# A change to a kernel

A Trainium2 kernel in raw Bass. Each change is traced through the code before it is run; then its result is given, and at the end why.

## The kernel

This version passes the check below. Parts that the changes do not touch are left out, as marked.

~~~python
from contextlib import ExitStack
import concourse.bass as bass
from concourse import mybir
F32 = mybir.dt.float32
F32R = mybir.dt.float32r
BF16 = mybir.dt.bfloat16
I32 = mybir.dt.int32
U32 = mybir.dt.uint32
ALU = mybir.AluOpType
ACT = mybir.ActivationFunctionType
AX_X = mybir.AxisListType.X
P = 128
def adaln_block(nc, x, attn_wT, ln_gamma, ln_beta, beta_ch, router_w, router_b, w1, b1, w2, b2, cT, wmod, out):
    B, S, D = x.shape
    E, _, F = w1.shape
    TOKENS = B * S
    KD = D // P
    KF = F // P
    TILES = TOKENS // P
    TG = 2
    GT = TG * P
    GROUPS = TILES // TG
    GPB = S // GT
    XFIRST = 8
    EPS = 1e-5
    TOPK = 2
    CAP = -((-12 * TOKENS * TOPK) // (10 * E))
    ET = -(-CAP // P)
    J = TOPK * TILES
    LAST_COLS = CAP + CAP % 2 - (ET - 1) * P
    CHUNKS = [(0, 2, 2 * P), (7, 3, 2 * P + LAST_COLS), (2, 3, 3 * P), (5, 2, 2 * P)]
    NCH = len(CHUNKS)
    SPARE = 1
    TILES_BEFORE = [sum(n for _, n, _ in CHUNKS[:c]) for c in range(NCH + 1)]
    assert TILES_BEFORE[-1] == ET
# ... lines 36 to 47 stand in the diff
            return keep.enter_context(nc.semaphore(name))
        def sb(name, shape, dt=F32, stack=keep):
            return stack.enter_context(nc.sbuf_tensor(name, shape, dt))
# ... lines 51 to 58 stand in the diff
        b1c = sb("b1c", [P, E, KF])
# ... lines 60 to 65 stand in the diff
        wraw = sb("wraw", [P, 4, KD, D], F32, early)
        wos = sb("wos", [P, KD, D], F32, early)
        wm = sb("wm", [P, KD, 6 * D], F32, early)
        modr = sb("modr", [B, 4, D], F32, early)
# ... lines 70 to 72 left out
        early.close()
# ... lines 74 to 77 left out
        sa_ = ExitStack()
        zeros = sb("zeros", [P, 256], F32, sa_)
# ... lines 80 to 117 left out
        x1 = two("x1_", [P, TG, D])
        h2 = two("h2_", [P, TG, D])
        h2T = two("h2T", [P, KD, GT])
        sa_.close()
        sr = ExitStack()
        rt = {n: sb(f"rt_{n}", [P, TILES, E], F32, sr) for n in ("eq1", "sc1", "oh1", "lg2", "eq2", "sc2", "oh2")}
        rm = {n: sb(f"rm_{n}", [P, TILES], F32, sr) for n in ("m1", "i1", "m2", "i2", "dl", "ex", "se")}
        OH = sb("OH", [P, J, E], BF16, sr)
        csum = sb("csum", [P, J, E], F32, sr)
        posa = sb("posa", [P, J, E], F32, sr)
        posb = sb("posb", [P, J, E], F32, sr)
        posc = sb("posc", [P, J, E], F32, sr)
        ohe = sb("ohe", [P, J, E], F32, sr)
        onesj = sb("onesj", [P, J], F32, sr)
        pos = sb("pos", [P, J], F32, sr)
        e10 = sb("e10", [P, J], F32, sr)
        kept = sb("kept", [P, J], F32, sr)
        posi = sb("posi", [P, J], I32, sr)
        hii = sb("hii", [P, J], I32, sr)
        loi = sb("loi", [P, J], I32, sr)
        lof = sb("lof", [P, J], F32, sr)
        hif = sb("hif", [P, J], F32, sr)
        colf = sb("colf", [P, J], F32, sr)
        coff = sb("coff", [P, J], F32, sr)
        col = sb("col", [P, J], F32, sr)
        ioi = sb("ioi", [P, P], I32, sr)
        io = sb("io", [P, P], F32, sr)
        eio = sb("eio", [P, E], F32, sr)
        erank = sb("erank", [P, E], F32, sr)
        pci = sb("pci", [P, 1], I32, sr)
        pcol = sb("pcol", [P, 1], F32, sr)
        jp1 = sb("jp1", [P, J], F32, sr)
        before = sb("before", [P, P], BF16, sr)
        onesb = sb("onesb", [P, P], BF16, sr)
        NC = E * ET
        JC = 16
        ohlo = sb("ohlo", [P, J, P], BF16, sr)
# ... lines 155 to 181 stand in the diff
        s_modrest_in = sem("mod_rest_in")
        s_beta = sem("beta_in")
        s_small = sem("small_inputs_in")
        s_modout = sem("mod_rows_out")
        s_mb = sem("mod_broadcast_in")
# ... lines 187 to 199 stand in the diff
            "attn_w_hi", "attn_w_lo", "wo_scaled_lo", "wo_hi", "zero_tile", "w1_hi", "w1_lo", "w2_hi", "w2_lo"))
        s_st = {n: sem(f"stats_{n}") for n in "xyh"}
        s_mv = {n: sem(f"meanvar_{n}") for n in "xyh"}
        s_rs = {n: sem(f"rstd_{n}") for n in "xyh"}
        (s_xn, s_xT, s_h32, s_hhi, s_hlo, s_v, s_q, s_g, s_state, s_y, s_gate, s_yT, s_yn, s_ynT, s_z, s_zg, s_zghi,
         s_zglo, s_o, s_x1, s_xn2, s_h2m, s_h2, s_h2T, s_h2Ts, s_lg, s_lgs) = (sem(n) for n in (
            "xn", "xT", "h32", "h_hi", "h_lo", "v_psum", "q_psum", "g_psum", "state", "y", "gate", "yT", "yn", "ynT",
            "z", "zg", "zg_hi", "zg_lo", "o_psum", "x1", "xn2", "h2_scaled", "h2", "h2T_psum", "h2T", "logits_psum",
            "logits"))
        s_go = sem("constants_ready")
        s_tick = sem("waits_held")
        s_modt, s_rc, s_dl, s_ohd, s_cs, s_ybz = (sem(n) for n in (
            "mod_parts", "routing_constants", "logit_delta", "chosen_experts", "tile_sums", "y_tile_cleared"))
        (s_rv, s_exp, s_cnt, s_oh, s_ohp, s_ohj, s_slots, s_idx) = (sem(n) for n in (
            "routing_steps", "exp_delta", "counts_psum", "onehots", "onehots_p", "onehots_j", "slots_psum", "index_tables"))
# ... lines 215 to 221 stand in the diff
        def hold(eng):
            eng.sem_inc(s_tick, 1)
        def f32(ap):
            return ap.bitcast(F32)
        def product(eng, dst, terms, done=None):
            n = len(terms)
            for i, (lh, ll, rh, rl) in enumerate(terms):
# ... lines 229 to 233 left out
        def sweep(eng, step):
            for s in range(-2, 4):
                step(s, s % 2)
            with eng.Fori(2, GROUPS // 2 - 1) as i:
                step(2 * i, 0)
                step(2 * i + 1, 1)
            for s in range(GROUPS - 2, GROUPS + 3):
                step(s, s % 2)
        def has(g):
            return not isinstance(g, int) or 0 <= g < GROUPS
        def stats(eng, n, g, r, src):
            hold(eng)
# ... lines 246 to 253 left out
        def rstd(eng, n, g, r):
            eng.wait_ge(s_mv[n], TG * g + TG)
            hold(eng)
            eng.tensor_scalar(ve[n][r][:], mv[n][r][:, :, 1], EPS, None, ALU.add).then_inc(s_rs[n], 1)
            eng.tensor_scalar(nm[n][r][:], mv[n][r][:, :, 0], -1.0, None, ALU.mult).then_inc(s_rs[n], 1)
            eng.wait_ge(s_rs[n], RSN[n] * g + 2)
            eng.tensor_tensor(rs[n][r][:], ve[n][r][:], neghalf[:], ALU.pow).then_inc(s_rs[n], 1)
            if n != "h":
                eng.wait_ge(s_rs[n], RSN[n] * g + 3)
                eng.tensor_tensor(nr[n][r][:], nm[n][r][:], rs[n][r][:], ALU.mult).then_inc(s_rs[n], 1)
        BX, BV, BQ, BG, BY, BN, BO, BH = range(8)
        def bank(b):
            return psum[:, b, :].rearrange("p (k n) -> p k n", k=2)
        block = keep.enter_context(nc.Block())
        @block.sync
        def _(sp):
            def load_x(g, r):
                need(sp, s_x[r], 16 * (g // 2))
                sp.dma_start(X[:, bass.ds(TG * g, TG), :], x_t[:, bass.ds(TG * g, TG), :]).then_inc(s_x[r], 16)
            load_x(0, 0)
            load_x(1, 1)
            sp.dma_start(wraw[:], attn_wT).then_inc(s_attnw, 16)
            for dst, src in ((gcol, ln_gamma), (bcol, ln_beta), (rw, router_w), (rb, router_b.partition_broadcast(P)),
                             (b1c, b1)):
                sp.dma_start(dst[:], src).then_inc(s_small, 16)
            for g in range(2, XFIRST):
                load_x(g, g % 2)
            sp.wait_ge(s_modrow, 4)
            sp.dma_start(mod_dram, modr[:].rearrange("b j d -> b (j d)")).then_inc(s_modout, 16)
            sp.wait_ge(s_modout, 16)
            mod_rows = mod_dram.rearrange("b (j d) -> b j d", j=4)
            sp.dma_start(MB[:], mod_rows[:, 0:3, :].partition_broadcast(P)).then_inc(s_mb, 16)
            sp.dma_start(GB[:], mod_rows[:, 3, :].partition_broadcast(P)).then_inc(s_mb, 16)
            with sp.Fori(XFIRST // 2, GROUPS // 2) as i:
# ... lines 288 to 310 stand in the diff
                sp.dma_start(W1raw[:], w1[e].rearrange("(k p) f -> p k f", p=P)).then_inc(s_w1, 16)
                sp.wait_ge(s_w2hi, KD * e)
                sp.wait_ge(s_w2lo, KD * e)
# ... lines 314 to 330 stand in the diff
            pool.memset(ident[:], 0.0).then_inc(s_pc, 1)
            pool.wait_ge(s_pc, 1)
            pool.affine_select(out=ident[:], in_=ident[:], compare_op=ALU.not_equal, fill=1.0, base=0,
                               pattern=[[-1, P]], channel_multiplier=1).then_inc(s_pc, 1)
# ... lines 335 to 340 left out
            for k in range(KD):
                pool.tensor_scalar(lamt[:, k, :], zeros[:, 0:GT], lam[:, k:k + 1], 0.0, ALU.add, ALU.add)\
                    .then_inc(s_lamt, 1)
            def scale_wo(b):
                if b == 0:
                    pool.wait_ge(s_attnw, 16)
                    pool.wait_ge(s_mb, 32)
                need(pool, s_wohi, b)
                for k in range(KD):
                    pool.tensor_tensor(wos[:, k, :], wraw[:, 3, k, :], MB[:, b, 0, :], ALU.mult).then_inc(s_wo, 1)
# ... lines 351 to 366 left out
            def step(s, r):
                g, q = s - 2, r
                if has(g):
# ... lines 370 to 373 left out
                    for t in range(TG):
                        pool.tensor_scalar(xn2[q][:, t, :], x1[q][:, t, :], nm["h"][q][:, t:t + 1],
                                           rs["h"][q][:, t:t + 1], ALU.add, ALU.mult).then_inc(s_xn2, 1)
                    if isinstance(g, int) and g == 0:
                        pool.wait_ge(s_mb, 16 * 2)
                    b = g // GPB
                    pool.wait_ge(s_xn2, TG * g + TG)
                    for t in range(TG):
                        pool.tensor_tensor(xn2[q][:, t, :], xn2[q][:, t, :], MB[:, b, 2, :], ALU.mult)\
                            .then_inc(s_h2m, 1)
                    need(pool, s_h2T, g - 1)
                    need(pool, s_h2out[q], 16 * (g // 2))
                    pool.wait_ge(s_h2m, TG * g + TG)
                    for t in range(TG):
                        pool.tensor_tensor(h2[q][:, t, :], xn2[q][:, t, :], MB[:, b, 1, :], ALU.add)\
# ... lines 389 to 395 left out
                if isinstance(s, int) and 0 <= s < B:
                    scale_wo(s)
                if isinstance(s, int) and GROUPS - 2 <= s < GROUPS + 2:
                    split_first(s - (GROUPS - 2))
            sweep(pool, step)
            pool.wait_ge(s_rv, 1)
            pool.iota(ioi[:], pattern=[[1, P]], base=0, channel_multiplier=0).then_inc(s_rc, 1)
            pool.iota(pci[:], pattern=[[0, 1]], base=0, channel_multiplier=1).then_inc(s_rc, 1)
# ... lines 404 to 419 stand in the diff
                pool.tensor_tensor(ohcp[:, js, 1, :], oheq[:, js, :],
                                   jp1[:, js].unsqueeze(2).broadcast_to([P, JC, NC]), ALU.mult).then_inc(s_ohj, 1)
            pool.wait_ge(s_idx, 1)
# ... lines 423 to 444 stand in the diff
                    t = t0 + i
# ... lines 446 to 480 stand in the diff
            act.dma_start(lamraw[:], beta_ch).then_inc(s_beta, 16)
            act.dma_start(ct[:], cT).then_inc(s_mod_in, 16)
            act.dma_start(wm[:, :, 0:2 * D], wmod_k[:, :, 0:2 * D]).then_inc(s_mod_in, 16)
            act.dma_start(wm[:, :, 2 * D:], wmod_k[:, :, 2 * D:]).then_inc(s_modrest_in, 16)
# ... lines 485 to 489 left out
            for w in range(3):
                act.activation(whi[:, w], wraw[:, w], ACT.Copy).then_inc(s_whi, 1)
            def step(s, r):
                q = 1 - r
                g = s + 1
                if has(g):
                    act.wait_ge(s_rs["x"], RSN["x"] * (g + 1))
                    need(act, s_xT, g - 1)
                    hold(act)
                    for t in range(TG):
                        act.activation(xn[q][:, t, :], X[:, TG * g + t, :], ACT.Identity, bias=nr["x"][q][:, t:t + 1],
                                       scale=rs["x"][q][:, t:t + 1]).then_inc(s_xn, 1)
                g = s - 1
                if has(g):
                    act.wait_ge(s_ynT, g + 1)
                    need(act, s_zg, g - 1)
                    if isinstance(g, int) and g == 0:
                        act.wait_ge(s_small, 16 * 5)
                    for k in range(KD):
                        act.activation(z[q][:, k, :], bank(BN)[:, k, :], ACT.Identity, bias=bcol[:, k:k + 1],
                                       scale=gcol[:, k:k + 1]).then_inc(s_z, 1)
# ... lines 511 to 516 left out
                if has(g):
                    act.wait_ge(s_zg, g + 1)
                    need(act, s_o, g - 1)
                    act.activation(zghi[q][:], zg[q][:], ACT.Copy).then_inc(s_zghi, 1)
                g = s + 1
                if has(g):
# ... lines 523 to 534 left out
                    act.activation(hhi[q][:], h32[q][:], ACT.Copy).then_inc(s_hhi, 1)
                g = s
                if has(g):
                    act.wait_ge(s_rs["y"], RSN["y"] * (g + 1))
                    need(act, s_ynT, g - 1)
                    for t in range(TG):
                        act.activation(yn[r][:, t, :], bank(BY)[:, t, :], ACT.Identity, bias=nr["y"][r][:, t:t + 1],
                                       scale=rs["y"][r][:, t:t + 1]).then_inc(s_yn, 1)
                g = s - 2
                if has(g):
                    act.wait_ge(s_h2T, g + 1)
                    need(act, s_lg, g - 1)
                    act.activation(h2T[r][:], bank(BH), ACT.Copy).then_inc(s_h2Ts, 1)
                if isinstance(s, int) and 0 <= s < B:
                    act.wait_ge(s_wo, 3 * s + 2)
                    act.activation(wohi[:, s], wos[:], ACT.Copy).then_inc(s_wohi, 1)
                if isinstance(s, int) and GROUPS - 2 <= s < GROUPS + 2:
                    i = s - (GROUPS - 2)
                    if i < KD:
                        act.wait_ge(s_w1, 16)
                        act.activation(W1hi[:, i, :], W1raw[:, i, :], ACT.Copy).then_inc(s_w1hi, 1)
                    else:
                        half = slice((i - KD) * KF // 2, (i - KD + 1) * KF // 2)
                        act.wait_ge(s_w2, 16)
                        act.activation(W2hi[:, half, :], W2raw[:, half, :], ACT.Copy).then_inc(s_w2hi, 1)
# ... lines 560 to 566 stand in the diff
                act.activation(ohcp[:, js, 0, :], oheq[:, js, :], ACT.Copy, scale=pcol[:, 0:1]).then_inc(s_ohp, 1)
            def rows_hi(e, c):
                _, _, n = CHUNKS[c]
                q = NCH * e + c
                act.wait_ge(s_tr, q + 1)
                need(act, s_w1ps, KF * (q - 1))
                for k in range(KD):
                    act.activation(hThi[c % 2][:, k, 0:n], psum[:, 6 + k, 0:n], ACT.Copy).then_inc(s_thi, 1)
            def expert(e, first, last):
                for c in range(NCH):
                    _, _, n = CHUNKS[c]
                    q = NCH * e + c
                    for m in range(KF):
                        act.wait_ge(s_w1ps, KF * q + m + 1)
                        need(act, s_glo, KF * q + m + 1 - NG)
                        hold(act)
                        act.activation(g32[m % NG][:, 0:n], psum[:, m % 4, 0:n], ACT.Gelu_apprx_tanh,
                                       bias=b1c[:, e, m:m + 1]).then_inc(s_gelu, 1)
                    if c == NCH - 1 and not last:
                        act.wait_ge(s_w1, 16 * (e + 2))
                        act.wait_ge(s_w1ps, KF * NCH * (e + 1))
                        for k in range(KD):
                            act.activation(W1hi[:, k, :], W1raw[:, k, :], ACT.Copy).then_inc(s_w1hi, 1)
                    if c + 1 < NCH:
                        rows_hi(e, c + 1)
                    elif not last:
                        rows_hi(e + 1, 0)
                    if c == 0 and not first:
                        act.wait_ge(s_w2, 16 * (e + 1))
                        act.wait_ge(s_w2ps, ET * e)
                        for k in range(2):
                            half = slice(k * KF // 2, (k + 1) * KF // 2)
                            act.activation(W2hi[:, half, :], W2raw[:, half, :], ACT.Copy).then_inc(s_w2hi, 1)
            act.wait_ge(s_idx, 1)
            rows_hi(0, 0)
            expert(0, True, False)
# ... lines 603 to 634 stand in the diff
                pe.wait_ge(s_sct, 1)
                for j in range(2):
                    for m in range(KD):
                        for k in range(KD):
                            mm = pe.matmul(psum[:, BG, (j * KD + m) * B:(j * KD + m + 1) * B],
# ... lines 640 to 642 left out
            def mod_rows():
                pe.wait_ge(s_modrest_in, 16)
                for b, n in ((BO, 1), (BH, 2)):
                    for k in range(KD):
                        mm = pe.matmul(psum[0:B, b, :], sct[:, k, :], wm[:, k, n * 512:(n + 1) * 512],
# ... lines 648 to 652 left out
            def turn(dst, src, r):
                for k in range(KD):
                    for t in range(TG):
                        last = pe.transpose(dst[:, k, t * P:(t + 1) * P], src[:, t, k * P:(k + 1) * P], ident[:])
                return last
            def project(w, g, r, done, dst):
                for m in range(KD):
                    ms = slice(m * P, (m + 1) * P)
                    product(pe, dst[:, m, :], [(whi[:, w, k, ms], wlo[:, w, k, ms], hhi[r][:, k, :], hlo[r][:, k, :])
                                               for k in range(KD)], done if m == KD - 1 else None)
            def step(s, r):
# ... lines 664 to 676 left out
                if has(g):
                    pe.wait_ge(s_h2Ts, g + 1)
                    need(pe, s_lgs, g)
                    pe.wait_ge(s_h32, KD * (min(g + 4, GROUPS) if isinstance(g, int) else g + 4))
# ... lines 681 to 704 left out
                if has(g):
                    b = g // GPB
                    pe.wait_ge(s_zghi, g + 1)
                    pe.wait_ge(s_zglo, g + 1)
                    if isinstance(g, int) and g == 0:
                        pe.wait_ge(s_modrow, 4)
                    need(pe, s_x1, g)
                    if isinstance(g, int):
                        pe.wait_ge(s_wo, 3 * min(g // GPB + 1, B))
                    else:
                        pe.wait_ge(s_wo, 3 * B)
                    for t in range(TG):
                        ts = slice(t * P, (t + 1) * P)
                        product(pe, bank(BO)[:, t, :], [(zghi[q][:, k, ts], zglo[q][:, k, ts], wohi[:, b, k, :],
                                                         wolo[:, b, k, :]) for k in range(KD)],
                                s_o if t == TG - 1 else None)
                g = s - 2
                if has(g):
                    pe.wait_ge(s_h2, TG * (g + 1))
                    need(pe, s_h2Ts, g)
# ... lines 725 to 731 stand in the diff
            for n in range(J // JC):
                pe.wait_ge(s_oh, 2 * n + 2)
                pe.wait_ge(s_ohp, n + 1)
                pe.wait_ge(s_ohj, n + 1)
                for j in range(n * JC, n * JC + JC):
                    mm = pe.matmul(psum[:, 2, 0:2 * NC], ohlo[:, j, :], ohcp[:, j].rearrange("p a c -> p (a c)"),
                                   start=(j == 0), stop=(j == J - 1))
            mm.then_inc(s_slots, 1)
            def rows(e, c):
                t0, n, _ = CHUNKS[c]
                q = NCH * e + c
                pe.wait_ge(s_gat[c], 16 * n * (e + 1))
                need(pe, s_thi, KD * q)
                need(pe, s_tlo, KD * q)
                for k in range(KD):
                    for i in range(n):
                        tr = pe.transpose(psum[:, 6 + k, i * P:(i + 1) * P], xg[:, t0 + i, k * P:(k + 1) * P], ident[:])
                tr.then_inc(s_tr, 1)
            def up(e, c, held):
                _, _, n = CHUNKS[c]
                q, r = NCH * e + c, c % 2
# ... lines 753 to 756 left out
                def hidden(w1_product):
                    for m in range(KF):
                        need(pe, s_gelu, KF * q + m + 1 - 4)
                        w1_product(psum[:, m % 4, 0:n], slice(m * P, (m + 1) * P))
# ... lines 761 to 768 left out
                else:
                    with pe.If(held > CHUNKS[c][0] * P):
# ... lines 771 to 773 left out
            def down(e, c, held=None):
                t0, nt, n = CHUNKS[c]
                q, r = NCH * e + c, c % 2
                pe.wait_ge(s_glo, KF * (q + 1))
                pe.wait_ge(s_w2hi, 2 * (e + 1))
                pe.wait_ge(s_w2lo, 2 * (e + 1))
                for i in range(nt):
# ... lines 781 to 787 stand in the diff
                                          for m in range(KF)], s_w2ps)
                    if c != SPARE:
                        full()
                    else:
                        with pe.If(held > (t0 + i) * P):
# ... lines 793 to 796 left out
            def expert(e, first, last):
                held = pe.value_load(load[0:1, bass.ds(e, 1)], min_val=0, max_val=TOPK * TOKENS)
                for c in range(NCH):
                    up(e, c, held)
                    if c + 1 < NCH:
                        rows(e, c + 1)
                    elif not last:
# ... lines 804 to 806 left out
                    elif not first:
                        down(e - 1, NCH - 1)
# ... lines 809 to 811 left out
            with pe.Fori(1, E - 1) as e:
# ... lines 813 to 816 left out
        def _(v):
            def mod_rows():
                v.wait_ge(s_modps, 1)
                for j, n in ((0, BO), (3, BH)):
# ... lines 821 to 823 left out
                    v.tensor_scalar(sgn[:, i, :], src, 0.0, 2.0, ALU.is_ge, ALU.mult).then_inc(s_modt, 1)
                v.tensor_copy(modr[:, 1, :], psum[0:B, BO, D:2 * D]).then_inc(s_modrow, 1)
                v.tensor_scalar(modr[:, 2, :], psum[0:B, BH, 0:D], 1.0, None, ALU.add).then_inc(s_modrow, 1)
# ... lines 827 to 832 left out
                for i, j in ((0, 0), (1, 3)):
                    v.scalar_tensor_tensor(out=modr[:, j, :], in0=sgn[:, i, :], scalar=1.0, in1=mag[:, i, :],
                                           op0=ALU.subtract, op1=ALU.mult).then_inc(s_modrow, 1)
            def mod_columns():
# ... lines 837 to 839 left out
                v.tensor_scalar(modc[:, 1], mc[:, 1], 1.0, None, ALU.add).then_inc(s_modc, 1)
# ... lines 841 to 844 left out
            def step(s, r):
# ... lines 846 to 854 left out
                if has(g):
# ... lines 856 to 860 left out
                    for k in range(KD):
# ... lines 862 to 870 left out
                        v.tensor_tensor_scan(state[:, k, r * GT:(r + 1) * GT], lamt[:, k, :], bank(BV)[:, k, :],
                                             init, ALU.mult, ALU.add).then_inc(s_state, 1)
# ... lines 873 to 875 left out
                    v.tensor_tensor(ysb[r][:], bank(BQ), state[:, :, r * GT:(r + 1) * GT], ALU.mult).then_inc(s_y, 1)
                g = s - 3
                if has(g):
                    v.wait_ge(s_lg, g + 1)
                    v.tensor_tensor(LG[:, bass.ds(TG * g, TG), :],
                                    psum[:, BX, 0:TG * E].rearrange("p (t e) -> p t e", t=TG),
                                    rb[:].unsqueeze(1).broadcast_to([P, TG, E]), ALU.add).then_inc(s_lgs, 1)
                g = s - 1
                if has(g):
# ... lines 885 to 887 left out
                    v.tensor_tensor(zg[q][:], z[q][:], gate[q][:], ALU.mult).then_inc(s_zg, 1)
# ... lines 889 to 902 left out
                if isinstance(s, int) and s == -1:
                    mod_rows()
                g = s - 1
                if has(g):
                    v.wait_ge(s_o, g + 1)
                    need(v, s_x1c[q], 16 * (g // 2))
                    need(v, s_xn2, TG * (g - 1))
                    v.tensor_tensor(x1[q][:], X[:, bass.ds(TG * g, TG), :], bank(BO), ALU.add).then_inc(s_x1, 1)
                    v.wait_ge(s_x1, g + 1)
                    stats(v, "h", g, q, [x1[q][:, t, :] for t in range(TG)])
            sweep(v, step)
            chain = [0]
            def link(ins):
                ins.then_inc(s_rv, 1)
                chain[0] += 1
                v.wait_ge(s_rv, chain[0])
            def over_e(ap):
                return ap.unsqueeze(2).broadcast_to([P, ap.shape[1], E])
# ... lines 921 to 931 stand in the diff
                                                op0=ALU.mult, op1=ALU.add))
                    link(v.tensor_reduce(rm["m2"][:], rt["lg2"][:], AX_X, ALU.max))
                    v.tensor_tensor(rm["dl"][:], rm["m2"][:], rm["m1"][:], ALU.subtract).then_inc(s_dl, 1)
                link(v.tensor_tensor(rt["eq" + n][:], lg, over_e(rm["m" + n][:]), ALU.is_equal))
                link(v.tensor_tensor(rt["sc" + n][:], rt["eq" + n][:], erank[:].unsqueeze(1).broadcast_to([P, TILES, E]),
                                     ALU.mult))
                link(v.tensor_reduce(rm["i" + n][:], rt["sc" + n][:], AX_X, ALU.max))
                link(v.tensor_tensor(rt["oh" + n][:], rt["sc" + n][:], over_e(rm["i" + n][:]), ALU.is_equal))
                k = int(n) - 1
                v.tensor_copy(OH[:, k * TILES:(k + 1) * TILES, :], rt["oh" + n][:]).then_inc(s_ohd, 1)
            v.wait_ge(s_ohd, 2)
            link(v.tensor_tensor(ohe[:], OH[:], eio[:].unsqueeze(1).broadcast_to([P, J, E]), ALU.mult))
# ... lines 944 to 951 stand in the diff
                v.tensor_tensor_scan(csum[:, :, e], onesj[:], tot[:, :, e], 0.0, ALU.mult, ALU.add).then_inc(s_cs, 1)
            v.wait_ge(s_cs, E)
            link(v.tensor_tensor(posa[:], psum[:, 0, :].rearrange("p (j e) -> p j e", e=E), csum[:], ALU.add))
            link(v.tensor_copy(load[:], csum[:, J - 1, :]))
            link(v.tensor_tensor(posb[:], posa[:], tot, ALU.subtract))
            link(v.tensor_tensor(posc[:], posb[:], OH[:], ALU.mult))
            link(v.tensor_reduce(pos[:], posc[:], AX_X, ALU.add))
            link(v.tensor_copy(posi[:], pos[:]))
            link(v.tensor_scalar(hii[:], posi[:], 7, None, ALU.arith_shift_right))
            link(v.tensor_scalar(loi[:], posi[:], P - 1, None, ALU.bitwise_and))
            link(v.tensor_copy(hif[:], hii[:]))
            link(v.tensor_copy(lof[:], loi[:]))
            link(v.tensor_scalar(kept[:], pos[:], float(CAP), -4.0 * NC, ALU.is_lt, ALU.mult))
            link(v.tensor_tensor(colf[:], hif[:], e10[:], ALU.add))
            link(v.tensor_tensor(coff[:], colf[:], kept[:], ALU.add))
            link(v.tensor_scalar(col[:], coff[:], 4.0 * NC, None, ALU.add))
            for n in range(J // JC):
                js = slice(n * JC, n * JC + JC)
                v.tensor_tensor(oheq[:, js, :], io[:, 0:NC].unsqueeze(1).broadcast_to([P, JC, NC]),
                                col[:, js].unsqueeze(2).broadcast_to([P, JC, NC]), ALU.is_equal).then_inc(s_oh, 1)
                v.tensor_tensor(ohlo[:, js, :], io[:].unsqueeze(1).broadcast_to([P, JC, P]),
                                lof[:, js].unsqueeze(2).broadcast_to([P, JC, P]), ALU.is_equal).then_inc(s_oh, 1)
            v.wait_ge(s_slots, 1)
            link(v.tensor_copy(tabp[:], psum[:, 2, 0:2 * NC]))
            link(v.tensor_scalar(tabj[:], tabp[:, NC:2 * NC], -1.0, float(P), ALU.add, ALU.mult))
# ... lines 977 to 984 stand in the diff
                q = NCH * e + c
                v.wait_ge(s_thi, KD * (q + 1))
                need(v, s_w1ps, KF * (q - 1))
                for k in range(KD):
                    v.tensor_tensor(hTlo[c % 2][:, k, 0:n], psum[:, 6 + k, 0:n], f32(hThi[c % 2][:, k, 0:n]),
# ... lines 990 to 1002 stand in the diff
                    q, r = NCH * e + c, c % 2
                    need(v, s_w2ps, ET * e + TILES_BEFORE[c - 1] if c >= 1 else ET * (e - 1) + TILES_BEFORE[NCH - 1])
                    for m in range(KF):
# ... lines 1006 to 1010 left out
                    if c == NCH - 1 and not last:
# ... lines 1012 to 1015 left out
                    if c + 1 < NCH:
                        rows_lo(e, c + 1)
                    elif not last:
# ... lines 1019 to 1021 left out
                    elif not first:
                        outputs(e - 1, NCH - 1)
                    if c == 0 and not first:
                        for k in range(2):
                            half = slice(k * KF // 2, (k + 1) * KF // 2)
# ... lines 1027 to 1032 left out
            rows_lo(0, 0)
            expert(0, True, False)
            expert(1, False, False)
            with v.Fori(2, E - 1) as e:
# ... lines 1037 to 1068 stand in the diff
    from concourse import mybir as _mybir
    from concourse.bass_utils import run_bass_kernel_spmd as _run
    a = {k: _np.asarray(v) for k, v in inputs.items()}
    D = a["L0_attn_x"].shape[-1]
# ... lines 1073 to 1076 left out
    E, F = a["L0_ffn_b1"].shape
    arrays = {
        "x": a["L0_attn_x"],
        "attn_wT": _np.stack([rows_by_chunk(a["L0_attn_W" + n].T) for n in "qvgo"], axis=1),
        "ln_gamma": a["L0_attn_ln_gamma"].reshape(K, P).T,
        "ln_beta": a["L0_attn_ln_beta"].reshape(K, P).T,
        "beta_ch": _np.repeat(a["L0_attn_beta"], D // heads).reshape(K, P).T,
# ... lines 1084 to 1089 left out
        "cT": rows_by_chunk(a["L0_c"].T),
# ... lines 1091 to 1094 left out
    for name in arrays:
        arrays[name] = _np.ascontiguousarray(arrays[name])
        args[name] = nc.dram_tensor(name, arrays[name].shape, _mybir.dt.from_np(arrays[name].dtype),
                                    kind="ExternalInput").ap()
# ... lines 1099 to 1102 left out
~~~

## The check

Each version is built for the chip and then run in the instruction-level simulator with its race detector on. The run must end, and the outputs must be finite and agree with the reference within bounds. A version can fail by a data race, a semaphore race, a deadlock, NaN or inf, wrong values, a read of memory that it has not written, or a refusal by the build. The simulator fills memory that was never written with NaN and refuses most reads of bytes that still belong to an earlier tile.

## Change 1, to the kernel above

~~~diff
--- before.py
+++ after.py
@@ -36,12 +36,12 @@
     MAXC = [max(CHUNKS[c][2] for c in range(NCH) if c % 2 == r) for r in range(2)]
     NEG = -3.0e38
     x_t = x.rearrange("b (t p) d -> p (b t) d", p=P)
-    out_t = out.rearrange("b (t p) d -> p (b t) d", p=P)
-    h2_dram = nc.dram_tensor("h2_rows", [TOKENS, D], F32, kind="Internal").ap()
-    y_dram = nc.dram_tensor("y_rows", [TOPK * TOKENS, D], F32, kind="Internal").ap()
+    DR = 2 * D + 2
+    rows_dram = nc.dram_tensor("token_rows", [TOKENS, DR], F32, kind="Internal").ap()
+    acc_dram = nc.dram_tensor("acc_rows", [TOKENS + ET * P, D], F32, kind="Internal").ap()
     mod_dram = nc.dram_tensor("mod_rows", [B, 4 * D], F32, kind="Internal").ap()
-    h2_t = h2_dram.rearrange("(t p) d -> p t d", p=P)
-    y_t = y_dram.rearrange("(t p) d -> p t d", p=P)
+    rows_t = rows_dram.rearrange("(t p) d -> p t d", p=P)
+    acc_t = acc_dram.rearrange("(t p) d -> p t d", p=P)
     keep = ExitStack()
     with keep:
         def sem(name):
@@ -51,8 +51,7 @@
         psum = keep.enter_context(nc.psum_tensor("psum", [P, 8, 512], F32))
         X = sb("X", [P, TILES, D])
         LG = sb("LG", [P, TILES, E])
-        gate1 = sb("gate1", [P, TILES])
-        gate2 = sb("gate2", [P, TILES])
+        gates = sb("gates", [P, TILES, TOPK])
         GB = sb("GB", [P, B, D])
         W1raw = sb("W1raw", [P, KD, F])
         W2raw = sb("W2raw", [P, KF, D])
@@ -60,6 +59,7 @@
         b2r = sb("b2r", [P, E, D])
         ident = sb("ident", [P, P])
         load = sb("load", [P, E], I32)
+        choice = sb("choice", [P, E, ET, TOPK])
         gidx = sb("gidx", [P, E, ET], I32)
         sidx = sb("sidx", [P, E, ET], I32)
         early = ExitStack()
@@ -155,27 +155,26 @@
         oheq = sb("oheq", [P, J, NC], BF16, sr)
         ohcp = sb("ohcp", [P, J, 2, NC], BF16, sr)
         tabp = sb("tabp", [P, 2 * NC], F32, sr)
-        tabj, tabv, tabe, tabs = (sb(n, [P, NC], F32, sr) for n in ("tabj", "tabv", "tabe", "tabs"))
+        tabj, tabv, tabe, tabo, tabg, tabs, spare = (sb(n, [P, NC], F32, sr) for n in (
+            "tabj", "tabv", "tabe", "tabo", "tabg", "tabs", "spare"))
+        sparei = sb("sparei", [P, NC], I32, sr)
         tabi = sb("tabi", [P, NC], I32, sr)
         sr.close()
         sf = ExitStack()
-        xg = sb("xg", [P, ET, D], F32, sf)
+        xg = sb("xg", [P, ET, DR], F32, sf)
         hThi = [sb(f"hThi{r}", [P, KD, MAXC[r]], F32R, sf) for r in range(2)]
         hTlo = [sb(f"hTlo{r}", [P, KD, MAXC[r]], F32R, sf) for r in range(2)]
         ghi = [sb(f"ghi{r}", [P, KF, MAXC[r]], F32R, sf) for r in range(2)]
         glo = [sb(f"glo{r}", [P, KF, MAXC[r]], F32R, sf) for r in range(2)]
         NG = 4
         g32 = [sb(f"g32_{r}", [P, max(MAXC)], F32, sf) for r in range(NG)]
+        yu = [sb(f"yu{r}", [P, D], F32, sf) for r in range(2)]
         yb = sb("yb", [P, ET, D], F32, sf)
+        gp = sb("gp", [P, ET, TOPK], F32, sf)
+        gs = sb("gs", [P, ET], F32, sf)
         gcur = sb("gcur", [P, ET], I32, sf)
         scur = sb("scur", [P, ET], I32, sf)
         sf.close()
-        sl = ExitStack()
-        NT = 4
-        def pair(name):
-            return [sb(f"{name}{r}", [P, NT, D], F32, sl) for r in range(2)]
-        y0, y1, yg, ys, yw, yo = (pair(n) for n in ("y0_", "y1_", "yg_", "ys_", "yw_", "yo_"))
-        sl.close()
         s_x = [sem(f"x_in{r}") for r in range(2)]
         s_attnw = sem("attn_weights_in")
         s_mod_in = sem("mod_inputs_in")
@@ -187,13 +186,14 @@
         s_w1 = sem("w1_in")
         s_w2 = sem("w2_in")
         s_b2 = sem("b2_in")
-        s_zero = sem("y_rows_zeroed")
+        s_zero = sem("spare_rows_zeroed")
+        s_gbout = sem("gb_rows_out")
+        s_gateout = sem("gates_out")
         s_h2out = [sem(f"h2_out{r}") for r in range(2)]
-        s_x1c = [sem(f"x1_kept{r}") for r in range(2)]
+        s_x1c = [sem(f"x1_out{r}") for r in range(2)]
         s_gat = [sem(f"gathered{c}") for c in range(NCH)]
         s_sca = [sem(f"scattered{c}") for c in range(NCH)]
-        s_yin = [sem(f"y_in{r}") for r in range(2)]
-        s_out = [sem(f"out{r}") for r in range(2)]
+        s_out = sem("out")
         (s_pc, s_sct, s_modps, s_modcps, s_modrow, s_modc, s_lam, s_lamt, s_whi, s_wlo, s_wo, s_wohi, s_zeros,
          s_w1hi, s_w1lo, s_w2hi, s_w2lo) = (sem(n) for n in (
             "pool_constants", "silu_c", "mod_rows_psum", "mod_cols_psum", "mod_rows", "mod_cols", "decay", "decay_tile",
@@ -215,7 +215,7 @@
         (s_tr, s_thi, s_tlo, s_w1ps, s_gelu, s_ghi, s_glo, s_w2ps, s_yb, s_gcur, s_scur) = (sem(n) for n in (
             "rowsT_psum", "rowsT_hi", "rowsT_lo", "w1_psum", "gelu", "gelu_hi", "gelu_lo", "w2_psum", "y_tile",
             "gather_indices", "scatter_indices"))
-        (s_yg, s_ys, s_yw, s_yo) = (sem(n) for n in ("y0_gated", "y_sum", "y_scaled", "out_tile"))
+        s_gates, s_gp, s_gs, s_yu = (sem(n) for n in ("gates", "slot_gate_parts", "slot_gates", "y_with_b2"))
         def need(eng, s, count):
             if not isinstance(count, int) or count > 0:
                 eng.wait_ge(s, count)
@@ -288,23 +288,27 @@
                 load_x(2 * i, 0)
                 load_x(2 * i + 1, 1)
             sp.wait_ge(s_zeros, 1)
+            sp.dma_start(acc_t[:, TILES:, :], zeros[:].unsqueeze(1).broadcast_to([P, ET, D])).then_inc(s_zero, 16)
+            sp.wait_ge(s_mb, 32)
             sp.dma_start(W1raw[:], w1[0].rearrange("(k p) f -> p k f", p=P)).then_inc(s_w1, 16)
             sp.dma_start(W2raw[:], w2[0].rearrange("(k p) d -> p k d", p=P)).then_inc(s_w2, 16)
             sp.dma_start(b2r[:], b2.partition_broadcast(P)).then_inc(s_b2, 16)
             def store_rows(g, r):
-                sp.dma_start(y_t[:, bass.ds(J // GROUPS * g, J // GROUPS), :],
-                             zeros[:].unsqueeze(1).broadcast_to([P, J // GROUPS, D])).then_inc(s_zero, 16)
+                sp.dma_start(rows_t[:, bass.ds(TG * g, TG), D:2 * D],
+                             GB[:, bass.ds(g // GPB, 1), :].broadcast_to([P, TG, D])).then_inc(s_gbout, 16)
                 sp.wait_ge(s_x1, g + 1)
                 need(sp, s_x1c[r], 16 * (g // 2))
-                sp.dma_start(X[:, bass.ds(TG * g, TG), :], x1[r][:]).then_inc(s_x1c[r], 16)
+                sp.dma_start(acc_t[:, bass.ds(TG * g, TG), :], x1[r][:]).then_inc(s_x1c[r], 16)
                 sp.wait_ge(s_h2, TG * (g + 1))
                 need(sp, s_h2out[r], 16 * (g // 2))
-                sp.dma_start(h2_t[:, bass.ds(TG * g, TG), :], h2[r][:]).then_inc(s_h2out[r], 16)
+                sp.dma_start(rows_t[:, bass.ds(TG * g, TG), 0:D], h2[r][:]).then_inc(s_h2out[r], 16)
             store_rows(0, 0)
             store_rows(1, 1)
             with sp.Fori(1, GROUPS // 2) as i:
                 store_rows(2 * i, 0)
                 store_rows(2 * i + 1, 1)
+            sp.wait_ge(s_gates, 2)
+            sp.dma_start(rows_t[:, :, 2 * D:], gates[:]).then_inc(s_gateout, 16)
             with sp.Fori(1, E) as e:
                 sp.wait_ge(s_w1hi, KD * e)
                 sp.wait_ge(s_w1lo, KD * e)
@@ -314,17 +318,8 @@
                 sp.dma_start(W2raw[:], w2[e].rearrange("(k p) d -> p k d", p=P)).then_inc(s_w2, 16)
             for c, (_, n, _) in enumerate(CHUNKS):
                 sp.wait_ge(s_sca[c], 16 * n * E)
-            def load_y(g, r):
-                if not isinstance(g, int):
-                    sp.wait_ge(s_yg, NT * (g - 1))
-                    sp.wait_ge(s_ys, NT * (g - 1))
-                sp.dma_start(y0[r][:], y_t[:, bass.ds(NT * g, NT), :]).then_inc(s_yin[r], 16)
-                sp.dma_start(y1[r][:], y_t[:, bass.ds(TILES + NT * g, NT), :]).then_inc(s_yin[r], 16)
-            load_y(0, 0)
-            load_y(1, 1)
-            with sp.Fori(1, TILES // NT // 2) as i:
-                load_y(2 * i, 0)
-                load_y(2 * i + 1, 1)
+            sp.dma_start(out.rearrange("b s d -> (b s) d"), acc_dram[0:TOKENS, :]).then_inc(s_out, 16)
+            sp.wait_ge(s_out, 16)
         @block.gpsimd
         def _(pool):
             pool.memset(zeros[:], 0.0).then_inc(s_zeros, 1)
@@ -404,16 +399,18 @@
             pool.memset(onesb[:], 1.0).then_inc(s_rc, 1)
             pool.memset(before[:], 1.0).then_inc(s_rc, 1)
             pool.memset(onesj[:], 1.0).then_inc(s_rc, 1)
-            pool.wait_ge(s_rc, 5)
+            pool.iota(sparei[:], pattern=[[0, E], [P, ET]], base=P, channel_multiplier=1).then_inc(s_rc, 1)
+            pool.wait_ge(s_rc, 6)
+            pool.tensor_copy(spare[:], sparei[:]).then_inc(s_rc, 1)
             pool.tensor_copy(io[:], ioi[:]).then_inc(s_rc, 1)
             pool.tensor_copy(pcol[:], pci[:]).then_inc(s_rc, 1)
             pool.affine_select(out=before[:], in_=before[:], compare_op=ALU.is_gt, fill=0.0, base=0,
                                pattern=[[1, P]], channel_multiplier=-1).then_inc(s_rc, 1)
-            pool.wait_ge(s_rc, 8)
+            pool.wait_ge(s_rc, 10)
             pool.tensor_scalar(eio[:], io[:, 0:E], float(ET), 0.0, ALU.mult, ALU.add).then_inc(s_rc, 1)
             pool.tensor_scalar(erank[:], io[:, 0:E], -1.0, float(E), ALU.mult, ALU.add).then_inc(s_rc, 1)
             pool.tensor_scalar(jp1[:], io[:, 0:J], 1.0, 0.0, ALU.add, ALU.add).then_inc(s_rc, 1)
-            pool.wait_ge(s_rc, 11)
+            pool.wait_ge(s_rc, 13)
             for n in range(J // JC):
                 js = slice(n * JC, n * JC + JC)
                 pool.wait_ge(s_oh, 2 * n + 2)
@@ -423,22 +420,26 @@
             pool.memset(yb[:, ET - 1, :], 0.0).then_inc(s_ybz, 1)
             for r in range(2):
                 pool.wait_ge(s_h2out[r], 16 * (GROUPS // 2))
-            pool.wait_ge(s_zero, 16 * GROUPS)
+            pool.wait_ge(s_gbout, 16 * GROUPS)
+            pool.wait_ge(s_gateout, 16)
             def gather(e, c):
                 t0, n, _ = CHUNKS[c]
                 need(pool, s_gat[c], 16 * n * e)
                 pool.tensor_copy(gcur[:, t0:t0 + n], gidx[:, e, t0:t0 + n]).then_inc(s_gcur, 1)
                 pool.wait_ge(s_gcur, NCH * e + c + 1)
                 need(pool, s_tr, NCH * (e - 1) + c + 1)
+                need(pool, s_yb, ET * (e - 1) + TILES_BEFORE[c + 1])
                 hold(pool)
                 for t in range(t0, t0 + n):
                     pool.indirect_dma_start(
-                        out=xg[:, t, :], out_offset=None, in_=h2_dram,
+                        out=xg[:, t, :], out_offset=None, in_=rows_dram,
                         in_offset=bass.IndirectOffsetOnAxis(ap=gcur[:, t:t + 1].bitcast(U32), axis=0),
                         bounds_check=TOKENS - 1, oob_is_err=False).then_inc(s_gat[c], 16)
             def scatter(e, c):
                 t0, n, _ = CHUNKS[c]
-                need(pool, s_sca[c], 16 * n * e)
+                if c == 0:
+                    for b, (_, nb, _) in enumerate(CHUNKS):
+                        need(pool, s_sca[b], 16 * nb * e)
                 pool.tensor_copy(scur[:, t0:t0 + n], sidx[:, e, t0:t0 + n]).then_inc(s_scur, 1)
                 pool.wait_ge(s_scur, NCH * e + c + 1)
                 for i in range(n):
@@ -446,35 +447,27 @@
                     pool.wait_ge(s_yb, ET * e + TILES_BEFORE[c] + i + 1)
                     hold(pool)
                     pool.indirect_dma_start(
-                        out=y_dram, out_offset=bass.IndirectOffsetOnAxis(ap=scur[:, t:t + 1].bitcast(U32), axis=0),
+                        out=acc_dram, out_offset=bass.IndirectOffsetOnAxis(ap=scur[:, t:t + 1].bitcast(U32), axis=0),
                         in_=yb[:, t, :], in_offset=None,
-                        bounds_check=TOPK * TOKENS - 1, oob_is_err=False).then_inc(s_sca[c], 16)
+                        bounds_check=TOKENS + ET * P - 1, compute_op=ALU.add).then_inc(s_sca[c], 16)
             def expert(e, first, last):
                 for c in range(NCH):
-                    if not last:
-                        gather(e + 1, c)
                     if c > 0:
                         scatter(e, c - 1)
+                        if not last:
+                            gather(e + 1, c - 1)
                     elif not first:
                         scatter(e - 1, NCH - 1)
-            for c in range(NCH):
-                gather(0, c)
+                        gather(e, NCH - 1)
+            for r in range(2):
+                pool.wait_ge(s_x1c[r], 16 * (GROUPS // 2))
+            pool.wait_ge(s_zero, 16)
             expert(0, True, False)
             expert(1, False, False)
             with pool.Fori(2, E - 1) as e:
                 expert(e, False, False)
             expert(E - 1, False, True)
             scatter(E - 1, NCH - 1)
-            def scale_y(g, r):
-                pool.wait_ge(s_ys, NT * (g + 1))
-                need(pool, s_yo, g - 1)
-                pool.tensor_tensor(yw[r][:], ys[r][:], GB[:, g * NT * P // S, :].unsqueeze(1).broadcast_to([P, NT, D]),
-                                   ALU.mult).then_inc(s_yw, 1)
-            scale_y(0, 0)
-            scale_y(1, 1)
-            with pool.Fori(1, TILES // NT // 2) as i:
-                scale_y(2 * i, 0)
-                scale_y(2 * i + 1, 1)
         @block.scalar
         def _(act):
             wmod_k = wmod.rearrange("(k p) n -> p k n", p=P)
@@ -560,7 +553,7 @@
             sweep(act, step)
             act.wait_ge(s_dl, 1)
             act.activation(rm["ex"][:], rm["dl"][:], ACT.Exp).then_inc(s_exp, 1)
-            act.wait_ge(s_rc, 11)
+            act.wait_ge(s_rc, 13)
             for n in range(J // JC):
                 js = slice(n * JC, n * JC + JC)
                 act.wait_ge(s_oh, 2 * n + 2)
@@ -603,32 +596,6 @@
             with act.Fori(1, E - 1) as e:
                 expert(e, False, False)
             expert(E - 1, False, True)
-            def gate_y(g, r):
-                act.wait_ge(s_yin[r], 32 * (g // 2 + 1))
-                need(act, s_ys, NT * (g - 1))
-                hold(act)
-                for t in range(NT):
-                    act.activation(yg[r][:, t, :], y0[r][:, t, :], ACT.Copy, scale=gate1[:, bass.ds(NT * g + t, 1)])\
-                        .then_inc(s_yg, 1)
-            def store(g, r):
-                act.wait_ge(s_yo, g + 1)
-                need(act, s_out[r], 16 * (g // 2))
-                act.dma_start(out_t[:, bass.ds(NT * g, NT), :], yo[r][:]).then_inc(s_out[r], 16)
-            gate_y(0, 0)
-            gate_y(1, 1)
-            store(0, 0)
-            gate_y(2, 0)
-            store(1, 1)
-            gate_y(3, 1)
-            with act.Fori(2, TILES // NT // 2) as i:
-                store(2 * i - 2, 0)
-                gate_y(2 * i, 0)
-                store(2 * i - 1, 1)
-                gate_y(2 * i + 1, 1)
-            for g in (TILES // NT - 2, TILES // NT - 1):
-                store(g, g % 2)
-            for r in range(2):
-                act.wait_ge(s_out[r], 16 * (TILES // NT // 2))
         @block.tensor
         def _(pe):
             def mod_columns():
@@ -725,7 +692,7 @@
                     turn(bank(BH), h2[r], r).then_inc(s_h2T, 1)
             sweep(pe, step)
             pe.wait_ge(s_ohd, 2)
-            pe.wait_ge(s_rc, 11)
+            pe.wait_ge(s_rc, 13)
             ohf = OH[:].rearrange("p j e -> p (j e)")
             pe.matmul(psum[:, 0, :], before[:], ohf, start=True, stop=True).then_inc(s_cnt, 1)
             pe.matmul(psum[:, 1, :], onesb[:], ohf, start=True, stop=True).then_inc(s_cnt, 1)
@@ -781,7 +748,7 @@
                     T = ET * e + TILES_BEFORE[c] + i
                     cols = slice(i * P, min((i + 1) * P, n))
                     M = cols.stop - cols.start
-                    need(pe, s_yb, T - 1)
+                    need(pe, s_yu, T - 1)
                     dst = psum[0:M, 4 + (TILES_BEFORE[c] + i) % 2, 0:D]
                     def full():
                         product(pe, dst, [(ghi[r][:, m, cols], glo[r][:, m, cols], W2hi[:, m, :], W2lo[:, m, :])
@@ -921,11 +888,11 @@
             v.wait_ge(s_lgs, GROUPS)
             for r in range(2):
                 v.wait_ge(s_h2out[r], 16 * (GROUPS // 2))
-            v.wait_ge(s_zero, 16 * GROUPS)
+            v.wait_ge(s_zero, 16)
             v.wait_ge(s_w2lo, 2)
             v.wait_ge(s_h2Ts, GROUPS)
             link(v.tensor_reduce(rm["m1"][:], LG[:], AX_X, ALU.max))
-            v.wait_ge(s_rc, 11)
+            v.wait_ge(s_rc, 13)
             for n, lg in (("1", LG[:]), ("2", rt["lg2"][:])):
                 if n == "2":
                     link(v.scalar_tensor_tensor(out=rt["lg2"][:], in0=rt["oh1"][:], scalar=NEG, in1=LG[:],
@@ -944,8 +911,9 @@
             link(v.tensor_reduce(e10[:], ohe[:], AX_X, ALU.add))
             v.wait_ge(s_exp, 1)
             link(v.tensor_scalar(rm["se"][:], rm["ex"][:], 1.0, None, ALU.add))
-            link(v.reciprocal(gate1[:], rm["se"][:]))
-            link(v.tensor_tensor(gate2[:], rm["ex"][:], gate1[:], ALU.mult))
+            v.reciprocal(gates[:, :, 0], rm["se"][:]).then_inc(s_gates, 1)
+            v.wait_ge(s_gates, 1)
+            v.tensor_tensor(gates[:, :, 1], rm["ex"][:], gates[:, :, 0], ALU.mult).then_inc(s_gates, 1)
             v.wait_ge(s_cnt, 2)
             tot = psum[:, 1, :].rearrange("p (j e) -> p j e", e=E)
             for e in range(E):
@@ -977,8 +945,15 @@
             link(v.tensor_tensor(tabv[:], tabj[:], tabp[:, 0:NC], ALU.add))
             link(v.tensor_copy(tabi[:], tabv[:]))
             link(v.tensor_scalar(gidx[:].rearrange("p e t -> p (e t)"), tabi[:], TOKENS - 1, None, ALU.bitwise_and))
-            link(v.tensor_scalar(tabe[:], tabp[:, NC:2 * NC], 0.5, 4.0 * TOKENS, ALU.is_lt, ALU.mult))
-            link(v.tensor_tensor(tabs[:], tabv[:], tabe[:], ALU.add))
+            v.tensor_scalar(choice[:, :, :, 0].rearrange("p e t -> p (e t)"), tabv[:], float(TOKENS), None, ALU.is_lt)\
+                .then_inc(s_rv, 1)
+            v.tensor_scalar(choice[:, :, :, 1].rearrange("p e t -> p (e t)"), tabv[:], float(TOKENS), None, ALU.is_ge)\
+                .then_inc(s_rv, 1)
+            v.tensor_copy(tabg[:], gidx[:].rearrange("p e t -> p (e t)")).then_inc(s_rv, 1)
+            chain[0] += 3
+            link(v.tensor_scalar(tabe[:], tabp[:, NC:2 * NC], 0.5, None, ALU.is_lt))
+            link(v.tensor_tensor(tabo[:], tabe[:], spare[:], ALU.mult))
+            link(v.tensor_tensor(tabs[:], tabg[:], tabo[:], ALU.add))
             v.tensor_copy(sidx[:].rearrange("p e t -> p (e t)"), tabs[:]).then_inc(s_idx, 1)
             def rows_lo(e, c):
                 _, _, n = CHUNKS[c]
@@ -990,13 +965,24 @@
                                     ALU.subtract).then_inc(s_tlo, 1)
             def outputs(e, c):
                 t0, nt, n = CHUNKS[c]
+                q = NCH * e + c
+                ts = slice(t0, t0 + nt)
                 need(v, s_sca[c], 16 * nt * e)
+                v.wait_ge(s_gat[c], 16 * nt * (e + 1))
+                v.tensor_tensor(gp[:, ts, :], xg[:, ts, 2 * D:], choice[:, e, ts, :], ALU.mult).then_inc(s_gp, 1)
+                v.wait_ge(s_gp, q + 1)
+                v.tensor_reduce(gs[:, ts], gp[:, ts, :], AX_X, ALU.add).then_inc(s_gs, 1)
                 for i in range(nt):
                     T = ET * e + TILES_BEFORE[c] + i
+                    u = yu[(TILES_BEFORE[c] + i) % 2]
                     M = min(P, n - i * P)
                     v.wait_ge(s_w2ps, T + 1)
-                    v.tensor_tensor(yb[0:M, t0 + i, :], psum[0:M, 4 + (TILES_BEFORE[c] + i) % 2, 0:D], b2r[0:M, e, :],
-                                    ALU.add).then_inc(s_yb, 1)
+                    v.tensor_tensor(u[0:M, :], psum[0:M, 4 + (TILES_BEFORE[c] + i) % 2, 0:D], b2r[0:M, e, :],
+                                    ALU.add).then_inc(s_yu, 1)
+                    v.wait_ge(s_yu, T + 1)
+                    v.wait_ge(s_gs, q + 1)
+                    v.scalar_tensor_tensor(out=yb[0:M, t0 + i, :], in0=u[0:M, :], scalar=gs[0:M, t0 + i:t0 + i + 1],
+                                           in1=xg[0:M, t0 + i, D:2 * D], op0=ALU.mult, op1=ALU.mult).then_inc(s_yb, 1)
             def expert(e, first, last):
                 for c in range(NCH):
                     _, _, n = CHUNKS[c]
@@ -1037,32 +1023,6 @@
                 expert(e, False, False)
             expert(E - 1, False, True)
             outputs(E - 1, NCH - 1)
-            def add_y(g, r):
-                v.wait_ge(s_yin[r], 32 * (g // 2 + 1))
-                need(v, s_yw, g - 1)
-                for t in range(NT):
-                    v.wait_ge(s_yg, NT * g + t + 1)
-                    v.scalar_tensor_tensor(out=ys[r][:, t, :], in0=y1[r][:, t, :], scalar=gate2[:, bass.ds(NT * g + t, 1)],
-                                           in1=yg[r][:, t, :], op0=ALU.mult, op1=ALU.add).then_inc(s_ys, 1)
-            for r in range(2):
-                v.wait_ge(s_x1c[r], 16 * (GROUPS // 2))
-            def finish(g, r):
-                v.wait_ge(s_yw, g + 1)
-                need(v, s_out[r], 16 * (g // 2))
-                v.tensor_tensor(yo[r][:], yw[r][:], X[:, bass.ds(NT * g, NT), :], ALU.add).then_inc(s_yo, 1)
-            add_y(0, 0)
-            add_y(1, 1)
-            finish(0, 0)
-            add_y(2, 0)
-            finish(1, 1)
-            add_y(3, 1)
-            with v.Fori(2, TILES // NT // 2) as i:
-                finish(2 * i - 2, 0)
-                add_y(2 * i, 0)
-                finish(2 * i - 1, 1)
-                add_y(2 * i + 1, 1)
-            for g in (TILES // NT - 2, TILES // NT - 1):
-                finish(g, g % 2)
 def kernel(**inputs):
     import numpy as _np
     import concourse.bacc as _bacc
~~~

### Trace

1. The diff, hunk by hunk.
 - Lines 36-47: `h2_dram` and `y_dram` become `rows_dram` [TOKENS, 2D+2] and `acc_dram` [TOKENS+ET*P, D].
 - Lines 51-65: `gates` replaces `gate1`/`gate2`; `choice` is new.
 - Lines 155-181: `tabo`, `tabg`, `spare`, `sparei`, `yu`, `gp`, `gs` are added; `xg` widens to DR; the `sl` buffers go.
 - Semaphores: `s_zero`, `s_gbout`, `s_gateout`, one `s_out`, `s_gates`, `s_gp`, `s_gs`, `s_yu`; `s_yin`, `s_yg`, `s_ys`, `s_yw`, `s_yo` go.
 - sync: spare rows zeroed, GB, x1, h2 and gates stored to DRAM, one final DRAM copy to `out`.
 - gpsimd: `spare` iota, `s_rc` counts, new waits in `gather`, accumulating `scatter`, reordered `expert`, start-up block replaced, `scale_y` removed.
 - scalar: `s_rc` 13, tail removed. tensor: `s_rc` 13, `need(pe, s_yu, T - 1)`.
 - vector: gates, choice, spare indices, gated `outputs`, tail removed.

2. Sizes. `wm` is read in blocks of 512 up to n=2, so 6D = 1536 and D = 256. `CHUNKS` sum to 10 tiles, so ET = 10. `psum[:, 0, :]` viewed as (j e) gives J*E = 512. E=8, J=64, TILES=32, TOKENS=4096 fit: CAP = 1229, ET = 10, NC = 80, LAST_COLS = 78. `TILES_BEFORE` is [0, 2, 5, 8, 10].

3. Do the `s_rc` counts agree? `ioi`, `pci`, `onesb`, `before`, `onesj`, `sparei` give 6. `spare`, `io`, `pcol` and the select give 10. `eio`, `erank`, `jp1` give 13. The waits for 6, 10 and 13 match on all engines.

4. Are the scatter rows right? An empty slot has `tabp` 0, so `tabj` = -128, `tabv` = -128, and `& 4095` gives 3968. `tabe` = 1 and `spare` = 128 + 128t + p, so `tabs` = 4096 + 128t + p. That lies under TOKENS+ET*P and is distinct per slot of one expert. A filled slot gives token j*128+p reduced modulo 4096, and `choice` picks gate 0 or 1 by `tabv < 4096`. The values close.

5. Can two accumulates hit one row at once? The Trainium skill warns that an accumulate's read and write are not held together, so the earlier DMA's semaphore must be awaited, and indices must be unique in one DMA. Within one expert a token occurs once, because the second choice masks the first through `NEG`. Across experts, `scatter(e, 0)` waits for `s_sca[b]` at 16*nb*e for every b. `scatter(e - 1, NCH - 1)` is issued at c=0, ahead of `scatter(e, 0)` at c=1, so those counts are reachable. The question closes on `need(pool, s_sca[b], 16 * nb * e)`.

6. Is `rows_dram` complete before a gather? Its columns come from `s_h2out`, `s_gbout` (16*GROUPS) and `s_gateout` (16). All three are awaited ahead of the expert section. `gates` is stored after `s_gates` reaches 2, one increment per column. `acc_dram` rows are awaited through `s_x1c` and `s_zero` before `expert(0, True, False)`.

7. Is `xg` held long enough? `outputs` now reads `xg` columns 2D: and D:2D. `gather(e, c)` waits `s_yb` at ET*(e-1)+TILES_BEFORE[c+1], the last read of that chunk. That wait covers the new late reads.

8. Who issues each gather? In the new `expert`, with e=0, first=True:
 - c=0: `if c > 0` is false and `elif not first` is false, so nothing is issued.
 - c=1: `scatter(0, 0)`, then `gather(1, 0)`.
 - c=2: `scatter(0, 1)`, then `gather(1, 1)`. c=3: `scatter(0, 2)`, then `gather(1, 2)`.
 With e=1, c=0: `scatter(0, 3)` then `gather(1, 3)`. Later experts repeat this.
 The argument of `gather` is therefore e+1 at least 1, or e with e at least 1. Which call covers expert 0?

9. The former start-up was `for c in range(NCH):` / `gather(0, c)`. Both lines carry a minus. In their place stand `for r in range(2):` / `pool.wait_ge(s_x1c[r], 16 * (GROUPS // 2))` and `pool.wait_ge(s_zero, 16)`. Could a hidden line still call it? Old line numbers settle this: `pool.wait_ge(s_yb` is 446, `def expert` 452, the removed loop 460-461, `expert(0, True, False)` 462 and `expert(1, False, False)` 463. The sole line between the two hunks is `t = t0 + i`. The omitted pool lines precede the end of the sweep, before `gather` is defined. So no `gather(0, c)` exists.

10. Consequence. PE runs `rows(0, 0)`, whose first wait is `pe.wait_ge(s_gat[c], 16 * n * (e + 1))`: `s_gat[0]` >= 32. Only gathers increment `s_gat[0]`, and the first on that chunk is `gather(1, 0)`. Pool reaches that only after `scatter(0, 0)`, which waits `s_yb` >= 1. `s_yb` comes from `outputs(0, 0)`, where the vector engine waits `s_gat[0]` >= 32 as well and then `s_w2ps` >= 1 from PE. The scalar engine stops in `rows_hi(0, 0)` on `s_tr` >= 1. Pool, PE, vector and scalar wait in a cycle.

11. Would `gather(1, 0)` pass on its own? It waits `s_gcur` >= NCH*1+0+1 = 5, while it is the first increment. The count 5 presumes four earlier gathers, which confirms that expert 0's are absent.

12. Could something be met earlier? The PSUM handover by `s_yu` at T-1 matches two alternating banks. In `outputs`, `scalar_tensor_tensor` takes its scalar from a [P,1] SBUF slice and two SBUF tensors starting at partition 0. The memset of `yb[:, ET - 1, :]` precedes the new `s_x1c` waits, while `x1` buffers of an earlier stack are read by DMA. Whether their bytes overlap depends on sizes left out, so a race there is possible only. The SBUF total cannot be formed for the same reason.

13. Weighing. Index arithmetic, counts and accumulate order close. The missing gathers for expert 0 stop every schedule at `s_gat[0]` >= 32. An early overlap race or a space refusal remains a lesser possibility. The forecast is a deadlock at the first expert.

Verdict before the run: it deadlocks (chance of passing: 3 in 100).

### Result

The version deadlocked.

~~~text
DeadlockException: Deadlock detected!
simulate(): machine quiescent with 27 timeline(s) still parked — deadlock:
  core 0 I-1634: parked on SemWait { wait: SyncWait { sync_type: semaphore, id: 197, ant_name: Some("rowsT_psum"), wait_mode: sem_ge_imm, wait_value: Some(1), wait_reg: None }, receive_overhead_ns: 8 }
  core 0 I-231: parked on SemWait { wait: SyncWait { sync_type: semaphore, id: 141, ant_name: Some("w1_hi"), wait_mode: sem_ge_reg, wait_value: None, wait_reg: Some("SP_tmp_228") }, receive_overhead_ns: 0 }
  core 0 I-3124: parked on SemWait { wait: SyncWait { sync_type: semaphore, id: 119, ant_name: Some("gathered0"), wait_mode: sem_ge_imm, wait_value: Some(32), wait_reg: None }, receive_overhead_ns: 29 }
  core 0 I-5681: parked on SemWait { wait: SyncWait { sync_type: semaphore, id: 198, ant_name: Some("rowsT_hi"), wait_mode: sem_ge_imm, wait_value: Some(2), wait_reg: None }, receive_overhead_ns: 7 }
[cut]
~~~

## Trying a fix

Steps 8 to 10 found it: nothing issues expert 0's gathers. PE's I-3124 waits for gathered0 at 32, the scalar engine's I-1634 for rowsT_psum at 1, and the vector engine's I-5681 for rowsT_hi at 2, in rows_lo(0, 0). The message is cut after four waits.

~~~diff
--- before.py
+++ after.py
@@ -463,4 +463,6 @@
                 pool.wait_ge(s_x1c[r], 16 * (GROUPS // 2))
             pool.wait_ge(s_zero, 16)
+            for c in range(NCH):
+                gather(0, c)
             expert(0, True, False)
             expert(1, False, False)
~~~

Four start-up gathers bring s_gat[0] to 32 and s_gcur to 4, so gather(1, 0) can meet its 5. Standing after the s_x1c and s_zero waits, they write xg only once those stores have landed. Later gathers each follow the scatter whose s_yb count they need, so no new cycle appears. The main risk is hidden until now: yb's memset before the s_x1c waits may overlap x1, depending on left-out sizes. A pass is likely. Chance of passing: 80 in 100.

The patched version passed the check.

The run confirms that four calls of `gather(0, c)` free the first expert, and that the version passes in the simulator; it was not run on a chip. The patch cures the fault. It holds these gathers behind the `s_x1c` and `s_zero` waits. Above those waits is another place, untested; whether `xg` shares bytes with `x1` depends on left-out lines. The overlap risk named for `yb` showed no race. That risk was not hidden until the patch: the memset stands above the missing gathers and behind the same `s_idx` wait that the scalar engine had passed in the deadlocked run.

## Why change 1 failed

The rule comes from the code: each wait needs an increment that can be issued before it. A pool `expert` that gathers for the next expert leaves the first expert's rows to a prologue. Before the change the loop of `gather(0, c)` ahead of `expert(0, True, False)` supplied them.

A chip would hang as well, since its engines wait on the same semaphores; a chip was not run.

The trace in hindsight. The forecast was right. Steps 8 to 10 decided it: enumerating the gather calls and following `s_gat[0]` >= 32 round the queues.

Step 10 gives the waits of `outputs(0, 0)` as the code has them, but leaves out where the vector engine parks: `rows_lo(0, 0)` comes before `expert(0, True, False)`, so it stops there on `s_thi` >= 2 and never reaches `outputs(0, 0)`. The cycle still holds. PE's call of `rows(0, 0)` is in left-out lines; the message bears it out with the wait for gathered0 at 32.

Step 2 inferred its sizes from printed lines, as the input shapes are not printed; every increment that step 3 counts is printed. Step 12 left the race over `x1` bytes and the space total open; the patched version keeps the same buffers and the same place of the `yb` memset and passes in the simulator, which for the race is no proof about a chip.

To carry over. When calls in a software-pipelined loop or its prologue are moved, list every call by its arguments and check that the work the first trip waits for is still issued, and ahead of any wait that depends on it.
